# A change to a kernel

A Trainium2 kernel in raw Bass. Each change is traced through the code before it is run; then its result is given, and at the end why.

## The inputs

The reference program's inputs, by name, type and shape:

~~~text
x: float32 [128, 64, 128]
ctx_1024: float32 [128, 64, 128]
L0_attn_Wq: float32 [128, 128]
L0_attn_Wk: float32 [128, 128]
L0_attn_Wv: float32 [128, 128]
L0_attn_Wo: float32 [128, 128]
L0_attn_bo: float32 [128]
L0_ffn_gate: float32 [128, 8]
L0_ffn_experts_w1: float32 [8, 128, 512]
L0_ffn_experts_w2: float32 [8, 512, 128]
L0_ffn_experts_w3: float32 [8, 128, 512]
~~~

## The kernel

This version passes the check below. Parts that the changes do not touch are left out, as marked.

~~~python
from contextlib import ExitStack
import numpy as np
import concourse.bass as bass
from concourse import mybir
from concourse.alu_op_type import AluOpType as ALU
ACT = mybir.ActivationFunctionType
AX = mybir.AxisListType
F32 = mybir.dt.float32
BF16 = mybir.dt.bfloat16
I32 = mybir.dt.int32
U32 = mybir.dt.uint32
P = 128
S = 64
NH = 16
HD = 8
UNROLL = 4
RING = 4
ROW = P + 2
EPS = 1e-5
def constants(n_tok, n_exp):
    p = np.arange(P)
    b, t = p // S, p % S
# ... lines 23 to 33 left out
    parts = {
# ... lines 35 to 42 left out
        "iota_e": np.broadcast_to(np.arange(n_exp), (P, n_exp)),
        "base_e": np.broadcast_to(np.arange(n_exp) * (n_tok + P), (P, n_exp)),
        "lane": p[:, None],
        "spare_id": (n_tok + p)[:, None],
        "ids": p[:, None] + P * np.arange(n_tok // P)[None, :],
        "tile_no": np.broadcast_to(np.arange(2 * n_tok // P + n_exp), (P, 2 * n_tok // P + n_exp)),
    }
    where, at = {}, 0
# ... lines 51 to 56 left out
class Item:
    def __init__(self, eng, i, snaps, off):
        self.eng, self.i, self.snaps, self.off = eng, i, snaps, off
    def slot(self, n):
        return self.off % n
    def number(self, lo=0, hi=None):
        return self.off if self.i is None else self.i * UNROLL + self.off
    def count(self, back=0):
        n = self.off + 1 - back
        if self.i is None:
            return n
        key = (UNROLL, n)
        if key not in self.snaps:
            self.snaps[key] = self.eng.snap(self.i * UNROLL + n)
        return self.snaps[key]
    def ring_count(self, per, back=0):
        n = (self.off - back) // RING + 1
        if self.i is None:
            return per * n
        key = (per, n)
        if key not in self.snaps:
            self.snaps[key] = self.eng.snap((self.i + n) * per)
        return self.snaps[key]
def wait(item, sem, back=0):
    if item.i is None and item.off + 1 - back <= 0:
        return
    item.eng.wait_ge(sem, item.count(back))
def wait_ring(item, sems, back=0, per=16):
    if item.i is None and item.off - back < 0:
        return
    item.eng.wait_ge(sems[(item.off - back) % RING], item.ring_count(per, back))
def run_steps(eng, n, first, lags, body):
    def alone(s):
        body(lambda lag: Item(eng, None, None, s - lag) if 0 <= s - lag < n else None)
    for s in range(first):
        alone(s)
    if n > first:
        with eng.Fori(0, (n - first) // UNROLL) as i:
            snaps = {}
            for k in range(UNROLL):
                body(lambda lag, k=k: Item(eng, i, snaps, first + k - lag))
    for s in range(n, n + lags):
        alone(s)
def build(nc, x, ctx, w_qkv, wo_by_token, bo, gate, w1, w3, w2, table, where, out):
    n_tok = x.shape[0]
    n_exp, inner = w1.shape[0], w1.shape[2]
    n_chunk = inner // P
    n_duo = n_tok // (2 * P)
    region = n_tok + P
    n_tiles = 2 * n_tok // P + n_exp
    A_FIRST, A_LAGS = 12, 5
    B_FIRST, B_LAGS = 4, 3
    C_SLICES = 4
    n_chunks_c = n_tok // P // C_SLICES
    C_FIRST, C_LAGS = 4, 1
    assert (n_duo - A_FIRST) % UNROLL == 0 and (n_tiles - B_FIRST) % UNROLL == 0
    xs = nc.dram_tensor("routed_rows", [n_exp * region + P, ROW], F32).ap()
    acc = nc.dram_tensor("residual_sum", [n_tok + P, P], F32).ap()
    x_duos = x.rearrange("(n u p) d -> n p u d", u=2, p=P)
    ctx_duos = ctx.rearrange("(n u p) d -> n p u d", u=2, p=P)
    acc_duos = acc[0:n_tok, :].rearrange("(n u p) d -> n p u d", u=2, p=P)
    acc_rows = acc[0:n_tok, :].rearrange("(p n) d -> p n d", p=P)
    out_rows = out.rearrange("(p n) d -> p n d", p=P)
    with ExitStack() as stack:
        def sb(name, shape, dt=F32):
            return stack.enter_context(nc.sbuf_tensor(name, [P, *shape], dt))
        def ps(name, n):
            return stack.enter_context(nc.psum_tensor(name, [P, n], F32))
        def sem(name):
            return stack.enter_context(nc.semaphore(name))
        def ring_sem(name):
            return [sem(f"{name}{i}") for i in range(RING)]
        tab = sb("tab", [table.shape[1]])
        def const(name):
            a, b = where[name]
            return tab[:, a:b]
        ident, tri = const("ident"), const("tri")
# ... lines 134 to 137 left out
        w1_sb = sb("w1_sb", [n_exp * inner])
        w3_sb = sb("w3_sb", [n_exp * inner])
        w2_sb = sb("w2_sb", [n_exp * inner])
        before_bf = sb("before_bf", [P], BF16)
        ones_bf = sb("ones_bf", [P], BF16)
        eps_c = sb("eps_c", [8])
        half_c = sb("half_c", [8])
        pad_rows = sb("pad_rows", [ROW])
        x_sb, ctx_sb = sb("x_sb", [RING, 2, P]), sb("ctx_sb", [RING, 2, P])
        x_t = sb("x_t", [2, 2, P])
        qkv = sb("qkv", [2, 2, 3 * P])
        prod_qk = sb("prod_qk", [2, HD, NH * NH])
# ... lines 150 to 153 left out
        prod_ev = sb("prod_ev", [2, NH, HD, NH])
# ... lines 155 to 169 left out
        xe = sb("xe", [RING, 2, 2, ROW])
# ... lines 171 to 181 left out
        n_t, cum = sb("n_t", [n_exp]), sb("cum", [n_exp])
        t_ge, t_exp, t_prev, t_base, t_dif = (sb(n, [n_tiles]) for n in ("t_ge", "t_exp", "t_prev", "t_base", "t_dif"))
        tile_exp, tile_base = sb("tile_exp", [n_tiles], I32), sb("tile_base", [n_tiles], I32)
        xg = sb("xg", [RING, ROW])
        xg_t = sb("xg_t", [2, P])
        sil = sb("sil", [2, inner])
        hid = sb("hid", [2, inner])
        hid_t = sb("hid_t", [2, inner])
        yw = sb("yw", [RING, P])
        tok_i = sb("tok_i", [RING, 1], I32)
        fin = sb("fin", [RING, C_SLICES, P])
        fstat, fmv = sb("fstat", [2, C_SLICES, 6]), sb("fmv", [2, C_SLICES, 2])
        fve, frs = sb("fve", [2, C_SLICES]), sb("frs", [2, C_SLICES])
        XT, SC, YY, TR = ps("XT", 512), ps("SC", 512), ps("YY", 512), ps("TR", 512)
        QKV, KV = ps("QKV", 1024), ps("KV", 1024)
        qkv_ps = QKV[:, :].rearrange("p (u c) -> p u c", u=2)[:, :, 0:3 * P]
        YT, Y = YY[:, 0:2 * P], YY[:, 2 * P:4 * P]
        X2T, LG, RANK = TR[:, 0:2 * P], TR[:, 256:256 + 2 * n_exp], TR[:, 288:288 + 3 * n_exp]
        tab_in, small_in, big_in = sem("tab_in"), sem("small_in"), sem("big_in")
        consts_ready, pool_consts = sem("consts_ready"), sem("pool_consts")
# ... lines 202 to 209 left out
        m_ready, sm_ready, den_ready, rden_ready, oraw_ready, on_ready = (
            sem(n) for n in ("m_ready", "sm_ready", "den_ready", "rden_ready", "oraw_ready", "on_ready"))
# ... lines 212 to 216 left out
        x1_ready, x2_ready, dn_ready, w1_ready, w2_ready = (
            sem(n) for n in ("x1_ready", "x2_ready", "dn_ready", "w1_ready", "w2_ready"))
# ... lines 219 to 222 left out
            sem(n) for n in ("xka_ready", "xkb_ready", "xk_ready", "kv_ready", "id_ready", "ev_ready"))
        ve1_ready, rs1_ready, ve2_ready, rs2_ready = (
            sem(n) for n in ("ve1_ready", "rs1_ready", "ve2_ready", "rs2_ready"))
        x_in, ctx_in, acc_out, routed_out = (ring_sem(n) for n in ("x_in", "ctx_in", "acc_out", "routed_out"))
        chain, padi_ready, table_ready, pads_out = sem("chain"), sem("padi_ready"), sem("table_ready"), sem("pads_out")
        spare_out = sem("spare_out")
        xg_in, added = ring_sem("xg_in"), ring_sem("added")
        xgt_done, gu_done, ht_done, down_done = (sem(n) for n in ("xgt_done", "gu_done", "ht_done", "down_done"))
        xgt_ready, sil_ready, ht_ready = (sem(n) for n in ("xgt_ready", "sil_ready", "ht_ready"))
        hid_ready, yw_ready, tok_ready = (sem(n) for n in ("hid_ready", "yw_ready", "tok_ready"))
        fin_in, fin_out = ring_sem("fin_in"), ring_sem("fin_out")
        fstat_ready, fmv_ready, fve_ready, frs_ready, fout_ready = (
            sem(n) for n in ("fstat_ready", "fmv_ready", "fve_ready", "frs_ready", "fout_ready"))
        marks = sb("marks", [6])
        marked = [sem(f"marked{n}") for n in range(6)]
        def stand(it, n):
            wait(it, marked[n], 1)
            if n < 4:
                it.eng.memset(marks[:, n:n + 1], 0.0).then_inc(marked[n], 1)
            else:
                it.eng.tensor_tensor(marks[:, n:n + 1], half_c[:, 0:1], half_c[:, 0:1], ALU.add).then_inc(marked[n], 1)
        def swapped(ap):
            return couples(ap)[:, :, ::-1]
        def couples(ap):
            return ap.rearrange("p (e w) -> p e w", w=2)
        def twice(ap):
            return ap.unsqueeze(1).to_broadcast([P, 2, ap.shape[1]])
        block = stack.enter_context(nc.Block())
        @block.sync
        def _(eng):
            eng.dma_start(tab[:, :], table).then_inc(tab_in, 16)
            eng.dma_start(w_qkv_sb[:, :], w_qkv).then_inc(small_in, 16)
            eng.dma_start(wo_sb[:, :, :], wo_by_token).then_inc(small_in, 16)
            eng.dma_start(bo_sb[:, :], bo).then_inc(small_in, 16)
            eng.dma_start(gate_sb[:, :], gate).then_inc(small_in, 16)
            eng.wait_ge(consts_ready, 1)
            eng.dma_start(acc[n_tok:n_tok + P, :], pad_rows[:, 0:P]).then_inc(spare_out, 16)
            def step(at):
                if z := at(0):
                    wait(z, res1_ready, RING)
                    eng.dma_start(x_sb[:, z.slot(RING), :, :], x_duos[z.number()]).then_inc(x_in[z.slot(RING)], 16)
                    wait(z, kv_ready, RING)
                    eng.dma_start(ctx_sb[:, z.slot(RING), :, :], ctx_duos[z.number()]).then_inc(ctx_in[z.slot(RING)], 16)
                if e := at(5):
                    wait(e, x2_ready)
                    eng.dma_start(acc_duos[e.number()], xe[:, e.slot(RING), :, 0, 0:P]).then_inc(acc_out[e.slot(RING)], 16)
            run_steps(eng, n_duo, A_FIRST, A_LAGS, step)
            for r in range(RING):
                eng.wait_ge(routed_out[r], 64 * n_duo // RING)
                eng.wait_ge(acc_out[r], 16 * n_duo // RING)
            eng.wait_ge(pads_out, 16 * (n_exp + 1))
            eng.wait_ge(spare_out, 16)
            eng.wait_ge(table_ready, 1)
            def load_tile(at):
                if t := at(0):
                    row = eng.value_load(tile_base[0:1, bass.ds(t.number(), 1)], min_val=0, max_val=n_exp * region)
                    wait(t, yw_ready, RING)
                    wait(t, tok_ready, RING)
                    eng.dma_start(xg[:, t.slot(RING), :], xs[bass.ds(row, P), :]).then_inc(xg_in[t.slot(RING)], 16)
            run_steps(eng, n_tiles, B_FIRST, 0, load_tile)
            for r in range(RING):
                eng.wait_ge(added[r], 16 * n_tiles // RING)
            def last_norm(at):
                if c := at(0):
                    wait_ring(c, fin_out, RING)
                    eng.dma_start(fin[:, c.slot(RING), :, :],
                                  acc_rows[:, bass.ds(c.number() * C_SLICES, C_SLICES), :]).then_inc(fin_in[c.slot(RING)], 16)
                if c := at(1):
                    wait(c, fout_ready)
                    eng.dma_start(out_rows[:, bass.ds(c.number() * C_SLICES, C_SLICES), :],
                                  fin[:, c.slot(RING), :, :]).then_inc(fin_out[c.slot(RING)], 16)
            run_steps(eng, n_chunks_c, C_FIRST, C_LAGS, last_norm)
            for r in range(RING):
                eng.wait_ge(fin_out[r], 16 * n_chunks_c // RING)
        @block.tensor
        def _(eng):
            eng.wait_ge(tab_in, 16)
            eng.wait_ge(small_in, 16 * 4)
            eng.wait_ge(consts_ready, 1)
            def step(at):
                z, a, b, c, d = (at(lag) for lag in range(5))
                if z:
                    wait_ring(z, x_in)
                    wait(z, xt_ready, 1)
                    for u in range(2):
                        mm = eng.transpose(XT[:, P * u:P * u + P], x_sb[:, z.slot(RING), u, :], ident)
                    mm.then_inc(xt_done, 1)
                if d:
                    wait(d, x2_ready)
                    wait(d, posf_ready, 1)
                    wait(d, cnt_ready, 1)
# ... lines 314 to 336 left out
                def kv_sums(n):
                    if n < 2:
                        wait(c, kvp_ready[n + 2], 1)
                    else:
                        wait(c, kvp_ready[n - 2])
                    eng.matmul(KV[:, 512 * (n % 2):512 * (n % 2) + 512], tri,
                               kv[:, c.slot(2), n // 2, 512 * (n % 2):512 * (n % 2) + 512],
                               start=True, stop=True).then_inc(kv_done[n], 1)
# ... lines 345 to 363 left out
                if d:
# ... lines 365 to 370 left out
                    for u in range(2):
                        mm = eng.matmul(RANK[:, 2 * n_exp:3 * n_exp], ones_bf[:, :], o[:, u, :],
                                        start=(u == 0), stop=(u == 1), skip_group_check=True)
                    mm.then_inc(rank_done, 1)
            run_steps(eng, n_duo, A_FIRST, A_LAGS, step)
            eng.wait_ge(big_in, 16 * (2 + n_chunk))
            eng.wait_ge(table_ready, 1)
            eng.wait_ge(pos_ready, n_duo)
            G = [QKV[:, 0:512], QKV[:, 512:1024]]
            U = [KV[:, 0:512], KV[:, 512:1024]]
            HT = [XT, SC]
            def tile_step(at):
                if t := at(0):
                    wait_ring(t, xg_in)
                    wait(t, xgt_ready, 1)
                    eng.transpose(TR[:, 0:P], xg[:, t.slot(RING), 0:P], ident).then_inc(xgt_done, 1)
                if t := at(2):
                    wait(t, hid_ready)
                    wait(t, ht_ready, 2)
                    for n in range(n_chunk):
                        mm = eng.transpose(HT[t.slot(2)][:, P * n:P * n + P], hid[:, t.slot(2), P * n:P * n + P], ident)
                    mm.then_inc(ht_done, 1)
                if t := at(1):
                    ex_no = eng.value_load(tile_exp[0:1, bass.ds(t.number(), 1)], min_val=0, max_val=n_exp - 1)
                    wait(t, xgt_ready)
                    wait(t, sil_ready, 2)
                    wait(t, hid_ready, 2)
                    cols = bass.ds(ex_no * inner, inner)
                    eng.matmul(G[t.slot(2)], xg_t[:, t.slot(2), :], w1_sb[:, cols], start=True, stop=True)
                    eng.matmul(U[t.slot(2)], xg_t[:, t.slot(2), :], w3_sb[:, cols],
                               start=True, stop=True).then_inc(gu_done, 1)
                if t := at(2):
                    ex_no = eng.value_load(tile_exp[0:1, bass.ds(t.number(), 1)], min_val=0, max_val=n_exp - 1)
                    wait(t, ht_ready)
                    wait(t, yw_ready, 1)
                    for n in range(n_chunk):
                        mm = eng.matmul(YY[:, 0:P], hid_t[:, t.slot(2), P * n:P * n + P],
                                        w2_sb[:, bass.ds(ex_no * inner + P * n, P)],
                                        start=(n == 0), stop=(n == n_chunk - 1))
                    mm.then_inc(down_done, 1)
            run_steps(eng, n_tiles, B_FIRST, B_LAGS, tile_step)
        @block.scalar
        def _(eng):
            eng.dma_start(w1_sb[:, :].rearrange("p (e i) -> p e i", e=n_exp), w1.rearrange("e h i -> h e i")).then_inc(big_in, 16)
            eng.dma_start(w3_sb[:, :].rearrange("p (e i) -> p e i", e=n_exp), w3.rearrange("e h i -> h e i")).then_inc(big_in, 16)
            w2_v = w2.rearrange("e (n p) h -> n p e h", p=P)
            w2_s = w2_sb[:, :].rearrange("p (e n h) -> p e n h", e=n_exp, n=n_chunk)
# ... lines 418 to 421 left out
            def step(at):
                z, a, b, d = (at(lag) for lag in (0, 1, 2, 4))
                if z:
                    wait(z, xt_done)
                    wait(z, qkv_done, 2)
                    eng.copy(x_t[:, z.slot(2), :, :].rearrange("p u t -> p (u t)"), XT[:, 0:2 * P]).then_inc(xt_ready, 1)
                if d:
                    wait(d, x2t_done)
                    wait(d, logit_done, 2)
                    eng.copy(x2_t[:, d.slot(2), :, :].rearrange("p u t -> p (u t)"), X2T).then_inc(x2t_ready, 1)
                if z:
                    wait(z, qkv_done)
                    wait(z, ev_ready, 2)
                    wait(z, qk_ready[1], 2)
                    eng.copy(qkv[:, z.slot(2), :, :], qkv_ps).then_inc(qkv_ready, 1)
                if b:
                    wait(b, on_ready)
                    wait(b, yt_done, 1)
                    for g in range(P // NH):
                        ins = eng.activation(o_g[:, :, :, g, :], o_n[:, b.slot(2), :, :, :], ACT.Copy,
                                             scale=const("group")[:, g:g + 1])
                    ins.then_inc(og_ready, 1)
                if a:
                    wait(a, sm_ready)
                    wait(a, ev_ready, 2)
                    wait(a, den_ready, 2)
                    eng.activation(e_sb[:, a.slot(2), :, :], s_m[:, :, :], ACT.Exp, scale=float(HD) ** -0.5).then_inc(e_ready, 1)
                if d:
                    wait(d, dlt_ready)
                    wait(d, w2_ready, 2)
                    eng.activation(ex[:, d.slot(2), :], dlt[:, d.slot(2), :], ACT.Exp).then_inc(ex_ready, 1)
                if b:
                    wait(b, yt_done)
                    wait(b, y_done, 1)
                    for u in range(2):
                        ins = eng.activation(y_t[:, u, :].rearrange("p (b h g) -> p b g h", b=2, h=NH),
                                             YT[:, P * u:P * u + P].rearrange("p (b g h) -> p b g h", b=2, h=NH),
                                             ACT.Identity, bias=bo_sb[:, :])
                    ins.then_inc(yt_ready, 1)
            run_steps(eng, n_duo, A_FIRST, A_LAGS, step)
            G = [QKV[:, 0:512], QKV[:, 512:1024]]
            HT = [XT, SC]
            def tile_step(at):
                if t := at(0):
                    wait(t, xgt_done)
                    wait(t, gu_done, 2)
                    eng.copy(xg_t[:, t.slot(2), :], TR[:, 0:P]).then_inc(xgt_ready, 1)
                if t := at(2):
                    wait(t, ht_done)
                    wait(t, down_done, 2)
                    eng.copy(hid_t[:, t.slot(2), :], HT[t.slot(2)][:, :]).then_inc(ht_ready, 1)
                if t := at(1):
                    wait(t, gu_done)
                    wait(t, hid_ready, 2)
                    eng.activation(sil[:, t.slot(2), :], G[t.slot(2)], ACT.Silu).then_inc(sil_ready, 1)
            run_steps(eng, n_tiles, B_FIRST, B_LAGS, tile_step)
        @block.vector
        def _(eng):
            eng.memset(ones_bf[:, :], 1.0)
            eng.memset(pad_rows[:, 0:P + 1], 0.0)
            eng.wait_ge(tab_in, 16)
            eng.tensor_copy(pad_rows[:, P + 1:ROW], const("spare_id"))
            eng.tensor_copy(before_bf[:, :], const("before"))
            eng.tensor_copy(cnt[:, :], const("base_e")).then_inc(consts_ready, 1)
            eng.wait_ge(consts_ready, 1)
            def statistics(it, mark, res, stat, mv, res_ready, stat_ready, mv_ready, used):
                s = it.slot(2)
# ... lines 489 to 499 left out
            def step(at):
                a, b, c, d = (at(lag) for lag in (1, 2, 3, 4))
                if a:
# ... lines 503 to 505 left out
                    for u in range(2):
                        q = qkv[:, s, u, 0:P].rearrange("p (d i) -> p d i", i=NH)
                        k = qkv[:, s, u, P:2 * P].rearrange("p (d j) -> p d j", j=NH)
                        eng.tensor_tensor(prod_qk[:, u, :, :].rearrange("p d (i j) -> p d i j", j=NH),
                                          q.unsqueeze(3).to_broadcast([P, HD, NH, NH]),
                                          k.unsqueeze(2).to_broadcast([P, HD, NH, NH]), ALU.mult).then_inc(qk_ready[u], 1)
                if c:
                    s = c.slot(2)
# ... lines 514 to 519 left out
                if d:
                    s = d.slot(2)
                    wait(d, rs2_ready)
                    wait_ring(d, routed_out, RING, 64)
                    wait_ring(d, acc_out, RING)
                    wait(d, x2t_done, RING)
                    for u in range(2):
                        ins = eng.tensor_scalar(xe[:, d.slot(RING), u, :, 0:P],
                                                res2[:, s, u, :].unsqueeze(1).to_broadcast([P, 2, P]),
                                                mv2[:, s, u, 0:1], rs2[:, s, u:u + 1], ALU.subtract, ALU.mult)
                    ins.then_inc(x2_ready, 1)
                if c:
                    s = c.slot(2)
                    wait(c, x1_ready)
                    wait(c, xq_ready, 1)
                    eng.tensor_tensor(xq_a[:, :, :], x1[:, s, :, :], twice(const("cq")), ALU.mult).then_inc(xqa_ready, 1)
                    for u in range(2):
                        ins = eng.tensor_tensor(couples(xq_b[:, u, :]), swapped(x1[:, s, u, :]), couples(const("sq")), ALU.mult)
# ... lines 538 to 540 left out
                    wait(c, kvp_ready[3], 1)
                    eng.tensor_tensor(xq[:, :, :], xq_a[:, :, :], xq_b[:, :, :], ALU.add).then_inc(xq_ready, 1)
                if b:
                    s = b.slot(2)
# ... lines 545 to 644 left out
                if d:
# ... lines 646 to 649 left out
                    eng.tensor_tensor(posf[:, :, :], RANK[:, 0:2 * n_exp].rearrange("p (u e) -> p u e", u=2),
                                      twice(cnt[:, :]), ALU.add).then_inc(posf_ready, 1)
                    wait(d, posf_ready)
                    eng.tensor_tensor(cnt[:, :], RANK[:, 2 * n_exp:3 * n_exp], cnt[:, :], ALU.add).then_inc(cnt_ready, 1)
                    wait(d, pos_ready, 1)
                    eng.tensor_tensor(posw[:, :, :, :], oh[:, s, :, :, :],
                                      posf[:, :, :].unsqueeze(2).to_broadcast([P, 2, 2, n_exp]), ALU.mult).then_inc(posw_ready, 1)
                    wait(d, posw_ready)
                    wait_ring(d, routed_out, RING, 64)
                    with nc.allow_low_precision(reason="whole numbers below 2**24"):
                        eng.tensor_reduce(pos[:, d.slot(RING), :], posw[:, :, :, :].rearrange("p u k e -> p (u k) e"),
                                          AX.X, ALU.add).then_inc(pos_ready, 1)
            run_steps(eng, n_duo, A_FIRST, A_LAGS, step)
            links = [0]
            def link(ins):
                links[0] += 1
                ins.then_inc(chain, 1)
                eng.wait_ge(chain, links[0])
            eng.wait_ge(cnt_ready, n_duo)
            link(eng.tensor_scalar(pad_f[:, :], cnt[:, :], const("lane"), None, ALU.add))
            eng.tensor_copy(pad_i[:, :], pad_f[:, :]).then_inc(padi_ready, 1)
            one = slice(0, 1)
            link(eng.tensor_tensor(c_cnt[one, :], cnt[one, :], const("base_e")[one, :], ALU.subtract))
            link(eng.tensor_scalar(c_int[one, :], c_cnt[one, :], float(P - 1), None, ALU.add))
# ... lines 674 to 688 left out
            link(eng.scalar_tensor_tensor(out=t_base[one, :], in0=t_prev[one, :], scalar=float(P), in1=t_base[one, :],
                                          op0=ALU.mult, op1=ALU.add))
            link(eng.tensor_scalar(t_ge[one, :], no, cum[one, n_exp - 1:n_exp], None, ALU.is_ge))
            link(eng.tensor_scalar(t_dif[one, :], t_base[one, :], -1.0, float(n_exp * region), ALU.mult, ALU.add))
            link(eng.tensor_tensor(t_dif[one, :], t_dif[one, :], t_ge[one, :], ALU.mult))
            link(eng.tensor_tensor(t_base[one, :], t_base[one, :], t_dif[one, :], ALU.add))
            link(eng.tensor_copy(tile_base[one, :], t_base[one, :]))
            eng.tensor_copy(tile_exp[one, :], t_exp[one, :]).then_inc(table_ready, 1)
            U = [KV[:, 0:512], KV[:, 512:1024]]
            def tile_step(at):
                if t := at(2):
                    wait(t, down_done)
                    wait_ring(t, added, RING)
                    s = t.slot(RING)
                    eng.tensor_scalar(yw[:, s, :], YY[:, 0:P], xg[:, s, P:P + 1], None, ALU.mult).then_inc(yw_ready, 1)
                    eng.tensor_copy(tok_i[:, s, :], xg[:, s, P + 1:ROW]).then_inc(tok_ready, 1)
                if t := at(1):
                    wait(t, sil_ready)
                    wait(t, ht_done, 2)
                    eng.tensor_tensor(hid[:, t.slot(2), :], U[t.slot(2)], sil[:, t.slot(2), :], ALU.mult).then_inc(hid_ready, 1)
            run_steps(eng, n_tiles, B_FIRST, B_LAGS, tile_step)
            def last_norm(at):
                if c := at(0):
                    s = c.slot(2)
                    wait_ring(c, fin_in)
                    wait(c, fmv_ready, 2)
                    for n in range(C_SLICES):
                        ins = eng.bn_stats(fstat[:, s, n, :], fin[:, c.slot(RING), n, :])
                    ins.then_inc(fstat_ready, 1)
                    wait(c, fstat_ready)
                    wait(c, fout_ready, 2)
                    stand(c, 3)
                    for n in range(C_SLICES):
                        ins = eng.bn_aggr(fmv[:, s, n, :], fstat[:, s, n, :])
                    ins.then_inc(fmv_ready, 1)
                if c := at(1):
                    s = c.slot(2)
                    wait(c, frs_ready)
                    for n in range(C_SLICES):
                        ins = eng.tensor_scalar(fin[:, c.slot(RING), n, :], fin[:, c.slot(RING), n, :],
                                                fmv[:, s, n, 0:1], frs[:, s, n:n + 1], ALU.subtract, ALU.mult)
                    ins.then_inc(fout_ready, 1)
            run_steps(eng, n_chunks_c, C_FIRST, C_LAGS, last_norm)
        @block.gpsimd
        def _(eng):
# ... lines 734 to 737 left out
            def rstd(it, mv, ve, rs, mv_ready, ve_ready, rs_ready, used):
                s = it.slot(2)
                wait(it, mv_ready)
                wait(it, rs_ready, 2)
                eng.tensor_tensor(ve[:, s, :], mv[:, s, :, 1], eps_c[:, 0:2], ALU.add).then_inc(ve_ready, 1)
                wait(it, ve_ready)
                wait(it, used, 2)
                eng.tensor_tensor(rs[:, s, :], ve[:, s, :], half_c[:, 0:2], ALU.pow).then_inc(rs_ready, 1)
            def step(at):
                a, b, c, d, e = (at(lag) for lag in (1, 2, 3, 4, 5))
                if c:
                    rstd(c, mv1, ve1, rs1, mv1_ready, ve1_ready, rs1_ready, x1_ready)
                if d:
                    rstd(d, mv2, ve2, rs2, mv2_ready, ve2_ready, rs2_ready, x2_ready)
                if b:
                    wait_ring(b, ctx_in)
                    cs = ctx_sb[:, b.slot(RING), :, :]
                    wait(b, xk_ready, 1)
                    eng.tensor_tensor(xk_a[:, :, :], cs, twice(const("ck")), ALU.mult).then_inc(xka_ready, 1)
                    for u in range(2):
                        ins = eng.tensor_tensor(couples(xk_b[:, u, :]), swapped(cs[:, u, :]), couples(const("sk")), ALU.mult)
                    ins.then_inc(xkb_ready, 1)
                    wait(b, xka_ready)
                    wait(b, xkb_ready)
                    wait(b, kv_ready, 1)
                    eng.tensor_tensor(xk[:, :, :], xk_a[:, :, :], xk_b[:, :, :], ALU.add).then_inc(xk_ready, 1)
                    wait(b, xk_ready)
                    wait(b, kv_done[3], 2)
                    for u in range(2):
                        ins = eng.tensor_tensor(
                            kv[:, b.slot(2), u, :].rearrange("p (h j i) -> p h j i", j=HD, i=HD),
                            xk[:, u, :].rearrange("p (h i) -> p h i", i=HD).unsqueeze(2).to_broadcast([P, NH, HD, HD]),
                            cs[:, u, :].rearrange("p (h j) -> p h j", j=HD).unsqueeze(3).to_broadcast([P, NH, HD, HD]),
                            ALU.mult)
                    ins.then_inc(kv_ready, 1)
                if e:
                    r = e.slot(RING)
                    wait(e, w2_ready)
                    eng.tensor_copy(xe[:, r, :, :, P + 1],
                                    const("ids")[:, bass.ds(e.number() * 2, 2)].unsqueeze(2).to_broadcast([P, 2, 2])
                                    ).then_inc(id_ready, 1)
                    wait(e, pos_ready)
                    wait(e, id_ready)
                    stand(e, 4)
                    for n in range(4):
                        eng.indirect_dma_start(out=xs, out_offset=bass.IndirectOffsetOnAxis(ap=pos[:, r, n:n + 1], axis=0),
                                               in_=xe[:, r, n // 2, n % 2, :], in_offset=None).then_inc(routed_out[r], 16)
                if a:
                    s = a.slot(2)
                    wait(a, e_ready)
                    wait(a, oraw_ready, 1)
                    for u in range(2):
                        ins = eng.tensor_tensor(
                            prod_ev[:, u, :, :, :],
                            e_sb[:, s, u, :].rearrange("p (i j) -> p i j", j=NH).unsqueeze(2).to_broadcast([P, NH, HD, NH]),
                            qkv[:, s, u, 2 * P:3 * P].rearrange("p (d j) -> p d j", j=NH).unsqueeze(1).to_broadcast([P, NH, HD, NH]),
                            ALU.mult)
                    ins.then_inc(ev_ready, 1)
            run_steps(eng, n_duo, A_FIRST, A_LAGS, step)
            eng.wait_ge(padi_ready, 1)
            for n in range(n_exp):
                eng.indirect_dma_start(out=xs, out_offset=bass.IndirectOffsetOnAxis(ap=pad_i[:, n:n + 1], axis=0),
                                       in_=pad_rows[:, :], in_offset=None).then_inc(pads_out, 16)
            eng.dma_start(xs[n_exp * region:n_exp * region + P, :], pad_rows[:, :]).then_inc(pads_out, 16)
            for r in range(RING):
                eng.wait_ge(acc_out[r], 16 * n_duo // RING)
            eng.wait_ge(spare_out, 16)
            def add_tile(at):
                if t := at(3):
                    s = t.slot(RING)
                    wait(t, yw_ready)
                    wait(t, tok_ready)
                    wait_ring(t, added, 1)
                    stand(t, 5)
                    eng.indirect_dma_start(out=acc, out_offset=bass.IndirectOffsetOnAxis(ap=tok_i[:, s, :], axis=0),
                                           in_=yw[:, s, :], in_offset=None, compute_op=ALU.add).then_inc(added[s], 16)
            run_steps(eng, n_tiles, B_FIRST, B_LAGS, add_tile)
            def last_norm(at):
                if c := at(0):
                    s = c.slot(2)
                    wait(c, fmv_ready)
                    wait(c, frs_ready, 2)
                    eng.tensor_tensor(fve[:, s, :], fmv[:, s, :, 1], eps_c[:, 0:C_SLICES], ALU.add).then_inc(fve_ready, 1)
                    wait(c, fve_ready)
                    wait(c, fout_ready, 2)
                    eng.tensor_tensor(frs[:, s, :], fve[:, s, :], half_c[:, 0:C_SLICES], ALU.pow).then_inc(frs_ready, 1)
            run_steps(eng, n_chunks_c, C_FIRST, C_LAGS, last_norm)
def kernel(x, ctx_1024, L0_attn_Wq, L0_attn_Wk, L0_attn_Wv, L0_attn_Wo, L0_attn_bo, L0_ffn_gate,
# ... lines 826 to 829 left out
    n_tok = shape[0] * shape[1]
    n_exp = L0_ffn_experts_w1.shape[0]
# ... lines 832 to 848 left out
    aps = {n: nc.dram_tensor(n, a.shape, mybir.dt.from_np(a.dtype), kind="ExternalInput").ap() for n, a in arrays.items()}
    out = nc.dram_tensor("out", (n_tok, P), F32, kind="ExternalOutput").ap()
# ... lines 851 to 854 left out
~~~

## The check

Each version is built for the chip and then run in the instruction-level simulator with its race detector on. The run must end, and the outputs must be finite and agree with the reference within bounds. A version can fail by a data race, a semaphore race, a deadlock, NaN or inf, wrong values, a read of memory that it has not written, or a refusal by the build. The simulator fills memory that was never written with NaN and refuses most reads of bytes that still belong to an earlier tile.

## Change 1, to the kernel above

~~~diff
--- before.py
+++ after.py
@@ -43,8 +43,8 @@
         "iota_e": np.broadcast_to(np.arange(n_exp), (P, n_exp)),
         "base_e": np.broadcast_to(np.arange(n_exp) * (n_tok + P), (P, n_exp)),
         "lane": p[:, None],
-        "spare_id": (n_tok + p)[:, None],
-        "ids": p[:, None] + P * np.arange(n_tok // P)[None, :],
+        "spare_id": (2 * n_tok + p)[:, None],
+        "ids": 2 * p[:, None] + 2 * P * (np.arange(2 * n_tok // P) // 2) + np.arange(2 * n_tok // P) % 2,
         "tile_no": np.broadcast_to(np.arange(2 * n_tok // P + n_exp), (P, 2 * n_tok // P + n_exp)),
     }
     where, at = {}, 0
@@ -105,17 +105,16 @@
     region = n_tok + P
     n_tiles = 2 * n_tok // P + n_exp
     A_FIRST, A_LAGS = 12, 5
-    B_FIRST, B_LAGS = 4, 3
+    B_FIRST, B_LAGS = 8, 3
     C_SLICES = 4
     n_chunks_c = n_tok // P // C_SLICES
-    C_FIRST, C_LAGS = 4, 1
+    C_FIRST, C_LAGS = 4, 2
     assert (n_duo - A_FIRST) % UNROLL == 0 and (n_tiles - B_FIRST) % UNROLL == 0
     xs = nc.dram_tensor("routed_rows", [n_exp * region + P, ROW], F32).ap()
-    acc = nc.dram_tensor("residual_sum", [n_tok + P, P], F32).ap()
+    halves = nc.dram_tensor("token_halves", [2 * n_tok + P, P], F32).ap()
     x_duos = x.rearrange("(n u p) d -> n p u d", u=2, p=P)
     ctx_duos = ctx.rearrange("(n u p) d -> n p u d", u=2, p=P)
-    acc_duos = acc[0:n_tok, :].rearrange("(n u p) d -> n p u d", u=2, p=P)
-    acc_rows = acc[0:n_tok, :].rearrange("(p n) d -> p n d", p=P)
+    half_rows = halves[0:2 * n_tok, :].rearrange("(p n k) d -> p n k d", p=P, k=2)
     out_rows = out.rearrange("(p n) d -> p n d", p=P)
     with ExitStack() as stack:
         def sb(name, shape, dt=F32):
@@ -184,12 +183,14 @@
         tile_exp, tile_base = sb("tile_exp", [n_tiles], I32), sb("tile_base", [n_tiles], I32)
         xg = sb("xg", [RING, ROW])
         xg_t = sb("xg_t", [2, P])
-        sil = sb("sil", [2, inner])
-        hid = sb("hid", [2, inner])
-        hid_t = sb("hid_t", [2, inner])
+        stage_b = prod_qk[:, :, :, :].rearrange("p u d i -> p (u d i)")
+        sil, hid, hid_t = (stage_b[:, n * 2 * inner:(n + 1) * 2 * inner].rearrange("p (s i) -> p s i", s=2)
+                           for n in range(3))
+        xh = sb("xh", [2, P])
         yw = sb("yw", [RING, P])
         tok_i = sb("tok_i", [RING, 1], I32)
-        fin = sb("fin", [RING, C_SLICES, P])
+        fin = prod_ev[:, :, :, :, :].rearrange("p u i d j -> p (u i d j)").rearrange(
+            "p (r n k d) -> p r n k d", r=RING, n=C_SLICES, k=2)
         fstat, fmv = sb("fstat", [2, C_SLICES, 6]), sb("fmv", [2, C_SLICES, 2])
         fve, frs = sb("fve", [2, C_SLICES]), sb("frs", [2, C_SLICES])
         XT, SC, YY, TR = ps("XT", 512), ps("SC", 512), ps("YY", 512), ps("TR", 512)
@@ -223,16 +224,16 @@
             sem(n) for n in ("xka_ready", "xkb_ready", "xk_ready", "kv_ready", "id_ready", "ev_ready"))
         ve1_ready, rs1_ready, ve2_ready, rs2_ready = (
             sem(n) for n in ("ve1_ready", "rs1_ready", "ve2_ready", "rs2_ready"))
-        x_in, ctx_in, acc_out, routed_out = (ring_sem(n) for n in ("x_in", "ctx_in", "acc_out", "routed_out"))
+        x_in, ctx_in, routed_out = (ring_sem(n) for n in ("x_in", "ctx_in", "routed_out"))
         chain, padi_ready, table_ready, pads_out = sem("chain"), sem("padi_ready"), sem("table_ready"), sem("pads_out")
-        spare_out = sem("spare_out")
-        xg_in, added = ring_sem("xg_in"), ring_sem("added")
-        xgt_done, gu_done, ht_done, down_done = (sem(n) for n in ("xgt_done", "gu_done", "ht_done", "down_done"))
-        xgt_ready, sil_ready, ht_ready = (sem(n) for n in ("xgt_ready", "sil_ready", "ht_ready"))
+        xg_in, half_out = ring_sem("xg_in"), ring_sem("half_out")
+        xgt_done, g_done, u_done, ht_done, down_done = (
+            sem(n) for n in ("xgt_done", "g_done", "u_done", "ht_done", "down_done"))
+        xgt_ready, sil_ready, ht_ready, xh_ready = (sem(n) for n in ("xgt_ready", "sil_ready", "ht_ready", "xh_ready"))
         hid_ready, yw_ready, tok_ready = (sem(n) for n in ("hid_ready", "yw_ready", "tok_ready"))
         fin_in, fin_out = ring_sem("fin_in"), ring_sem("fin_out")
-        fstat_ready, fmv_ready, fve_ready, frs_ready, fout_ready = (
-            sem(n) for n in ("fstat_ready", "fmv_ready", "fve_ready", "frs_ready", "fout_ready"))
+        fsum_ready, fstat_ready, fmv_ready, fve_ready, frs_ready, fout_ready = (
+            sem(n) for n in ("fsum_ready", "fstat_ready", "fmv_ready", "fve_ready", "frs_ready", "fout_ready"))
         marks = sb("marks", [6])
         marked = [sem(f"marked{n}") for n in range(6)]
         def stand(it, n):
@@ -255,42 +256,36 @@
             eng.dma_start(wo_sb[:, :, :], wo_by_token).then_inc(small_in, 16)
             eng.dma_start(bo_sb[:, :], bo).then_inc(small_in, 16)
             eng.dma_start(gate_sb[:, :], gate).then_inc(small_in, 16)
-            eng.wait_ge(consts_ready, 1)
-            eng.dma_start(acc[n_tok:n_tok + P, :], pad_rows[:, 0:P]).then_inc(spare_out, 16)
             def step(at):
                 if z := at(0):
                     wait(z, res1_ready, RING)
                     eng.dma_start(x_sb[:, z.slot(RING), :, :], x_duos[z.number()]).then_inc(x_in[z.slot(RING)], 16)
                     wait(z, kv_ready, RING)
                     eng.dma_start(ctx_sb[:, z.slot(RING), :, :], ctx_duos[z.number()]).then_inc(ctx_in[z.slot(RING)], 16)
-                if e := at(5):
-                    wait(e, x2_ready)
-                    eng.dma_start(acc_duos[e.number()], xe[:, e.slot(RING), :, 0, 0:P]).then_inc(acc_out[e.slot(RING)], 16)
             run_steps(eng, n_duo, A_FIRST, A_LAGS, step)
             for r in range(RING):
                 eng.wait_ge(routed_out[r], 64 * n_duo // RING)
-                eng.wait_ge(acc_out[r], 16 * n_duo // RING)
             eng.wait_ge(pads_out, 16 * (n_exp + 1))
-            eng.wait_ge(spare_out, 16)
             eng.wait_ge(table_ready, 1)
             def load_tile(at):
                 if t := at(0):
                     row = eng.value_load(tile_base[0:1, bass.ds(t.number(), 1)], min_val=0, max_val=n_exp * region)
                     wait(t, yw_ready, RING)
                     wait(t, tok_ready, RING)
+                    wait(t, xh_ready, RING)
                     eng.dma_start(xg[:, t.slot(RING), :], xs[bass.ds(row, P), :]).then_inc(xg_in[t.slot(RING)], 16)
             run_steps(eng, n_tiles, B_FIRST, 0, load_tile)
             for r in range(RING):
-                eng.wait_ge(added[r], 16 * n_tiles // RING)
+                eng.wait_ge(half_out[r], 16 * n_tiles // RING)
             def last_norm(at):
                 if c := at(0):
                     wait_ring(c, fin_out, RING)
-                    eng.dma_start(fin[:, c.slot(RING), :, :],
-                                  acc_rows[:, bass.ds(c.number() * C_SLICES, C_SLICES), :]).then_inc(fin_in[c.slot(RING)], 16)
-                if c := at(1):
+                    eng.dma_start(fin[:, c.slot(RING), :, :, :],
+                                  half_rows[:, bass.ds(c.number() * C_SLICES, C_SLICES), :, :]).then_inc(fin_in[c.slot(RING)], 16)
+                if c := at(2):
                     wait(c, fout_ready)
                     eng.dma_start(out_rows[:, bass.ds(c.number() * C_SLICES, C_SLICES), :],
-                                  fin[:, c.slot(RING), :, :]).then_inc(fin_out[c.slot(RING)], 16)
+                                  fin[:, c.slot(RING), :, 0, :]).then_inc(fin_out[c.slot(RING)], 16)
             run_steps(eng, n_chunks_c, C_FIRST, C_LAGS, last_norm)
             for r in range(RING):
                 eng.wait_ge(fin_out[r], 16 * n_chunks_c // RING)
@@ -380,25 +375,18 @@
             U = [KV[:, 0:512], KV[:, 512:1024]]
             HT = [XT, SC]
             def tile_step(at):
+                if t := at(1):
+                    ex_no = eng.value_load(tile_exp[0:1, bass.ds(t.number(), 1)], min_val=0, max_val=n_exp - 1)
+                    cols = bass.ds(ex_no * inner, inner)
+                    wait(t, xgt_ready)
+                    wait(t, sil_ready, 2)
+                    eng.matmul(G[t.slot(2)], xg_t[:, t.slot(2), :], w1_sb[:, cols], start=True, stop=True).then_inc(g_done, 1)
+                    wait(t, hid_ready, 2)
+                    eng.matmul(U[t.slot(2)], xg_t[:, t.slot(2), :], w3_sb[:, cols], start=True, stop=True).then_inc(u_done, 1)
                 if t := at(0):
                     wait_ring(t, xg_in)
                     wait(t, xgt_ready, 1)
                     eng.transpose(TR[:, 0:P], xg[:, t.slot(RING), 0:P], ident).then_inc(xgt_done, 1)
-                if t := at(2):
-                    wait(t, hid_ready)
-                    wait(t, ht_ready, 2)
-                    for n in range(n_chunk):
-                        mm = eng.transpose(HT[t.slot(2)][:, P * n:P * n + P], hid[:, t.slot(2), P * n:P * n + P], ident)
-                    mm.then_inc(ht_done, 1)
-                if t := at(1):
-                    ex_no = eng.value_load(tile_exp[0:1, bass.ds(t.number(), 1)], min_val=0, max_val=n_exp - 1)
-                    wait(t, xgt_ready)
-                    wait(t, sil_ready, 2)
-                    wait(t, hid_ready, 2)
-                    cols = bass.ds(ex_no * inner, inner)
-                    eng.matmul(G[t.slot(2)], xg_t[:, t.slot(2), :], w1_sb[:, cols], start=True, stop=True)
-                    eng.matmul(U[t.slot(2)], xg_t[:, t.slot(2), :], w3_sb[:, cols],
-                               start=True, stop=True).then_inc(gu_done, 1)
                 if t := at(2):
                     ex_no = eng.value_load(tile_exp[0:1, bass.ds(t.number(), 1)], min_val=0, max_val=n_exp - 1)
                     wait(t, ht_ready)
@@ -408,6 +396,12 @@
                                         w2_sb[:, bass.ds(ex_no * inner + P * n, P)],
                                         start=(n == 0), stop=(n == n_chunk - 1))
                     mm.then_inc(down_done, 1)
+                if t := at(1):
+                    wait(t, hid_ready)
+                    wait(t, ht_ready, 2)
+                    for n in range(n_chunk):
+                        mm = eng.transpose(HT[t.slot(2)][:, P * n:P * n + P], hid[:, t.slot(2), P * n:P * n + P], ident)
+                    mm.then_inc(ht_done, 1)
             run_steps(eng, n_tiles, B_FIRST, B_LAGS, tile_step)
         @block.scalar
         def _(eng):
@@ -462,18 +456,21 @@
             G = [QKV[:, 0:512], QKV[:, 512:1024]]
             HT = [XT, SC]
             def tile_step(at):
+                if t := at(1):
+                    wait_ring(t, xg_in)
+                    wait(t, yw_ready, 2)
+                    eng.mul(xh[:, t.slot(2), :], xg[:, t.slot(RING), 0:P], 0.5).then_inc(xh_ready, 1)
+                    wait(t, g_done)
+                    wait(t, hid_ready, 2)
+                    eng.activation(sil[:, t.slot(2), :], G[t.slot(2)], ACT.Silu).then_inc(sil_ready, 1)
                 if t := at(0):
                     wait(t, xgt_done)
-                    wait(t, gu_done, 2)
+                    wait(t, u_done, 2)
                     eng.copy(xg_t[:, t.slot(2), :], TR[:, 0:P]).then_inc(xgt_ready, 1)
-                if t := at(2):
+                if t := at(1):
                     wait(t, ht_done)
                     wait(t, down_done, 2)
                     eng.copy(hid_t[:, t.slot(2), :], HT[t.slot(2)][:, :]).then_inc(ht_ready, 1)
-                if t := at(1):
-                    wait(t, gu_done)
-                    wait(t, hid_ready, 2)
-                    eng.activation(sil[:, t.slot(2), :], G[t.slot(2)], ACT.Silu).then_inc(sil_ready, 1)
             run_steps(eng, n_tiles, B_FIRST, B_LAGS, tile_step)
         @block.vector
         def _(eng):
@@ -521,7 +518,6 @@
                     s = d.slot(2)
                     wait(d, rs2_ready)
                     wait_ring(d, routed_out, RING, 64)
-                    wait_ring(d, acc_out, RING)
                     wait(d, x2t_done, RING)
                     for u in range(2):
                         ins = eng.tensor_scalar(xe[:, d.slot(RING), u, :, 0:P],
@@ -696,24 +692,27 @@
             eng.tensor_copy(tile_exp[one, :], t_exp[one, :]).then_inc(table_ready, 1)
             U = [KV[:, 0:512], KV[:, 512:1024]]
             def tile_step(at):
-                if t := at(2):
-                    wait(t, down_done)
-                    wait_ring(t, added, RING)
-                    s = t.slot(RING)
-                    eng.tensor_scalar(yw[:, s, :], YY[:, 0:P], xg[:, s, P:P + 1], None, ALU.mult).then_inc(yw_ready, 1)
-                    eng.tensor_copy(tok_i[:, s, :], xg[:, s, P + 1:ROW]).then_inc(tok_ready, 1)
                 if t := at(1):
+                    wait(t, u_done)
                     wait(t, sil_ready)
                     wait(t, ht_done, 2)
                     eng.tensor_tensor(hid[:, t.slot(2), :], U[t.slot(2)], sil[:, t.slot(2), :], ALU.mult).then_inc(hid_ready, 1)
+                if t := at(2):
+                    s = t.slot(RING)
+                    wait(t, down_done)
+                    wait(t, xh_ready)
+                    wait_ring(t, half_out, RING)
+                    eng.scalar_tensor_tensor(out=yw[:, s, :], in0=YY[:, 0:P], scalar=xg[:, s, P:P + 1], in1=xh[:, t.slot(2), :],
+                                             op0=ALU.mult, op1=ALU.add).then_inc(yw_ready, 1)
+                    eng.tensor_copy(tok_i[:, s, :], xg[:, s, P + 1:ROW]).then_inc(tok_ready, 1)
             run_steps(eng, n_tiles, B_FIRST, B_LAGS, tile_step)
             def last_norm(at):
-                if c := at(0):
+                if c := at(1):
                     s = c.slot(2)
-                    wait_ring(c, fin_in)
+                    wait(c, fsum_ready)
                     wait(c, fmv_ready, 2)
                     for n in range(C_SLICES):
-                        ins = eng.bn_stats(fstat[:, s, n, :], fin[:, c.slot(RING), n, :])
+                        ins = eng.bn_stats(fstat[:, s, n, :], fin[:, c.slot(RING), n, 0, :])
                     ins.then_inc(fstat_ready, 1)
                     wait(c, fstat_ready)
                     wait(c, fout_ready, 2)
@@ -721,12 +720,12 @@
                     for n in range(C_SLICES):
                         ins = eng.bn_aggr(fmv[:, s, n, :], fstat[:, s, n, :])
                     ins.then_inc(fmv_ready, 1)
-                if c := at(1):
+                if c := at(2):
                     s = c.slot(2)
                     wait(c, frs_ready)
                     for n in range(C_SLICES):
-                        ins = eng.tensor_scalar(fin[:, c.slot(RING), n, :], fin[:, c.slot(RING), n, :],
-                                                fmv[:, s, n, 0:1], frs[:, s, n:n + 1], ALU.subtract, ALU.mult)
+                        y = fin[:, c.slot(RING), n, 0, :]
+                        ins = eng.tensor_scalar(y, y, fmv[:, s, n, 0:1], frs[:, s, n:n + 1], ALU.subtract, ALU.mult)
                     ins.then_inc(fout_ready, 1)
             run_steps(eng, n_chunks_c, C_FIRST, C_LAGS, last_norm)
         @block.gpsimd
@@ -774,7 +773,7 @@
                     r = e.slot(RING)
                     wait(e, w2_ready)
                     eng.tensor_copy(xe[:, r, :, :, P + 1],
-                                    const("ids")[:, bass.ds(e.number() * 2, 2)].unsqueeze(2).to_broadcast([P, 2, 2])
+                                    const("ids")[:, bass.ds(e.number() * 4, 4)].rearrange("p (u k) -> p u k", k=2)
                                     ).then_inc(id_ready, 1)
                     wait(e, pos_ready)
                     wait(e, id_ready)
@@ -799,21 +798,21 @@
                 eng.indirect_dma_start(out=xs, out_offset=bass.IndirectOffsetOnAxis(ap=pad_i[:, n:n + 1], axis=0),
                                        in_=pad_rows[:, :], in_offset=None).then_inc(pads_out, 16)
             eng.dma_start(xs[n_exp * region:n_exp * region + P, :], pad_rows[:, :]).then_inc(pads_out, 16)
-            for r in range(RING):
-                eng.wait_ge(acc_out[r], 16 * n_duo // RING)
-            eng.wait_ge(spare_out, 16)
-            def add_tile(at):
+            def scatter_tile(at):
                 if t := at(3):
                     s = t.slot(RING)
                     wait(t, yw_ready)
                     wait(t, tok_ready)
-                    wait_ring(t, added, 1)
                     stand(t, 5)
-                    eng.indirect_dma_start(out=acc, out_offset=bass.IndirectOffsetOnAxis(ap=tok_i[:, s, :], axis=0),
-                                           in_=yw[:, s, :], in_offset=None, compute_op=ALU.add).then_inc(added[s], 16)
-            run_steps(eng, n_tiles, B_FIRST, B_LAGS, add_tile)
+                    eng.indirect_dma_start(out=halves, out_offset=bass.IndirectOffsetOnAxis(ap=tok_i[:, s, :], axis=0),
+                                           in_=yw[:, s, :], in_offset=None).then_inc(half_out[s], 16)
+            run_steps(eng, n_tiles, B_FIRST, B_LAGS, scatter_tile)
             def last_norm(at):
                 if c := at(0):
+                    wait_ring(c, fin_in)
+                    y = fin[:, c.slot(RING), :, :, :]
+                    eng.tensor_tensor(y[:, :, 0, :], y[:, :, 0, :], y[:, :, 1, :], ALU.add).then_inc(fsum_ready, 1)
+                if c := at(1):
                     s = c.slot(2)
                     wait(c, fmv_ready)
                     wait(c, frs_ready, 2)
~~~

### Trace

1. The hunks, in order.
 - Constants: `spare_id` becomes 2·n_tok+p; `ids` gets two columns per token tile.
 - Sizes: `B_FIRST` 4→8, `C_LAGS` 1→2; DRAM `acc` gives way to `halves` of 2·n_tok+128 rows, viewed as `half_rows`.
 - Buffers: `sil`, `hid`, `hid_t` become views of `prod_qk`, `fin` a view of `prod_ev`; `xh` is new.
 - Semaphores: `acc_out`, `spare_out`, `added`, `gu_done` go; `half_out`, `g_done`, `u_done`, `xh_ready`, `fsum_ready` come.
 - Sync: the spare-row store and the acc stores go; `xh_ready` is waited on before reuse of `xg`; `fin` holds both halves; stores move to lag 2.
 - Tensor: the G and U matmuls come first, the `hid` transposes move to lag 1.
 - Scalar: `mul` into `xh`; new order.
 - Vector: the `acc_out` wait goes; `scalar_tensor_tensor` makes `yw`; the norm shifts by one lag.
 - GpSimd: ids come from four columns; a plain scatter replaces the accumulate and its `wait_ring(t, added, 1)`; a sum of halves is added.

2. Ids. Column j holds 2p + 256·(j//2) + j%2, which is 2·token + k for token tile j//2. Duo e reads columns 4e..4e+3 as (u k): e=0 gives tiles 0,0,1,1 with k 0,1,0,1, and e=1 starts at column 4, tile 2. The shape [P,2,2] matches `xe[:, r, :, :, P + 1]`. Every token has two distinct rows in `halves`, written by its two routed copies, so rows 0..2·n_tok-1 are covered once. Each half gets 0.5·x plus the weighted expert result, and their sum is the old residual sum.

3. Views. `prod_qk` has 2·8·256 = 4096 floats per partition. `HT[t.slot(2)][:, :]` copied into `hid_t` makes inner 512, so the three views take 3·1024 = 3072. `prod_ev` has 2·16·8·16 = 4096 and `fin` needs 4·4·2·128 = 4096. Could an old reader still use them? `sil` is first written after `g_done`, and PE waits for `table_ready` and `pos_ready` at n_duo first, at the end of the routing work. `fin` is loaded after every `half_out`, later still. SBUF use shrinks apart from `xh` and the id columns.

4. Does the new tile order deadlock? Step 0: PE transposes tile 0, scalar copies `xg_t`. Step 1: PE has `xgt_ready` for 0, runs G and U, transposes tile 1, then waits `hid_ready` for 0. Scalar at step 1 does `xh` and Silu of 0 after `g_done`, and vector makes `hid` from `u_done` and `sil_ready`; PE then transposes and scalar copies `hid_t`. Step 2: down of tile 0 needs `ht_ready` of 0, already produced. At a middle step s=10, down(8) needs `yw_ready` for 7, made by vector at step 9 after down(7) at PE step 9. Scalar `xh`(9) needs `yw_ready` for 7 too. No cycle appears. The drain steps use plain items; last down is n_tiles-1 at s=n_tiles+1.

5. Reuse in stage B. `xg_t` is overwritten after `u_done` two back; matmuls complete in order, so G has read it as well. G waits `sil_ready` two back, U waits `hid_ready` two back, `hid` waits `ht_done`, `hid_t` waits `down_done`, and HT waits `ht_ready`. YY waits `yw_ready` one back. G and U are separate banks by slot, and XT and SC are separate tensors. `xh` slot t%2 waits `yw_ready` two back, the only reader. `xg` slots now also wait `xh_ready` four back.

6. Operands of the new instruction: in0 is `YY` in PSUM, in1 `xh` and the scalar in SBUF. The Trainium skill allows one PSUM tensor input per VectorE instruction, and there is exactly one. GpSimd's sum touches SBUF only. Scalar `mul` is SBUF to SBUF.

7. Counts with B_FIRST=8: loop items have off = 8+k-lag, so lag 2 back 4 gives off-back from 2 to 5, ring counts i+1 or i+2, all positive. n_tiles-8 and n_tiles-4 have the same remainder by 4. For `half_out`, tile t+4 increments only after `yw`(t+4), which follows the vector wait for tile t on that ring entry; no two tiles share an in-flight semaphore.

8. Final norm. GpSimd step s sums chunk s after `fin_in`, then takes rstd of s-1 after `fmv_ready`; vector step s does statistics of s-1 after `fsum_ready`, then normalises s-2 after `frs_ready` from GpSimd step s-1. Sync stores s-2 and loads s after `fin_out` of s-4, whose store was issued at step s-2. Loop offs at lag 2 start at 2 and at lag 1 at 3, so back 2 gives a count of 2. `fin` slots and both halves are released through that chain.

9. Removed waits. The `acc_out` waits guarded DMA reads of `xe` and rows of `acc`; both uses are gone. `spare_out` guarded initial zeros that nothing reads now. `wait_ring(t, added, 1)` did a different job: it held scatter t until scatter t-1 had landed. Are all scatter targets disjoint without it?

10. Real rows are disjoint by step 2. Pad rows carry `spare_id` 2·n_tok+p. Total rows over all tiles are 2·n_tok + 128·n_exp, with 2·n_tok real ones, so 128·n_exp pad rows are scattered to only 128 spare rows: with more than one expert, different tiles must write the same spare rows. Tiles at or past `cum`'s last entry take `t_base` n_exp·region, the same all-pad block of `xs`; two such tiles t and t+1 write all of `halves[2n_tok:2n_tok+128]` each. A partly filled expert tile also writes some of them.

11. What orders scatter t and t+1? `yw_ready` and `tok_ready` for t+1 come from vector, which waits `half_out` only four back. `stand(t, 5)` orders a mark instruction, not a DMA. Both leave on the GpSimd queue, and the Trainium skill states that two DMAs through the same engine or queue are not ordered; the completion semaphore is the ordering. No wait on `half_out` of t precedes scatter t+1, so the two writes to the spare rows are unordered. They hold equal values, 0·y + 0.5·0 = 0, and `half_rows` stops at 2·n_tok, so no output changes.

12. Is a detector that resolves addresses consistent with the passing code? The four routed scatters per duo are also issued with no wait between them, onto `xs`, but their positions are distinct, as are the pad blocks past each expert's count. They show that the whole `xs` extent cannot be charged to each scatter; they do not show that equal rows would be accepted.

13. Weighing. Data flow, counts, aliasing and operands hold. The one fault is a DRAM write-write overlap on the spare rows between neighbouring tile scatters, left open by the removed `wait_ring(t, added, 1)`. It harms no value, so the forecast rests on the detector seeing indirect DRAM writes by row and counting equal-valued writes. A data race is forecast, with real doubt; otherwise the version should pass.

Verdict before the run: it fails with a data race (chance of passing: 46 in 100).

### Result

The version failed with a data race.

~~~text
RaceCondition: Single-core race (core 0)
WRITE(token_halves) without proper synchronization with prior op WRITE(token_halves) that updates half_out2 to 528, but this WRITE only waited on half_out2 >= 512. Both are SDMA packets (numbered per (queue, engine) ring, over the whole run, in the order their producers registered them): prior is packet #267 on SWDGE queue 0 (qPoolDynamic) engine 11; current is packet #268 on SWDGE queue 0 (qPoolDynamic) engine 0: different SDMA engines of one queue, and nothing but a waited semaphore orders packets across engines. Remedy: wait the earlier DMA's semaphore before issuing the later one, or keep  [cut]
Prior Instruction I-6337 :  PL DMACopy out=[dt.float32@token_halves_set:[[128, 16512], [1, 128]]] in=[dt.float32@yw_set+256:[[512, 128], [1, 128]], dt.int32@tok_i_set+2:[[4, 128], [1, 1]], R[Pool_last_index_6335]] queue=qPoolDynamic mode=Copy oob_is_err=True cce_op=AluOpType.bypass single_packet=False ant_dge_precooked=False  update:S[half_out2]+=16
Current Instruction I-6346 :  PL DMACopy out=[dt.float32@token_halves_set:[[128, 16512], [1, 128]]] in=[dt.float32@yw_set+384:[[512, 128], [1, 128]], dt.int32@tok_i_set+3:[[4, 128], [1, 1]], R[Pool_last_index_6344]] queue=qPoolDynamic mode=Copy oob_is_err=True cce_op=AluOpType.bypass single_packet=False ant_dge_precooked=False  update:S[half_out3]+=16
~~~

## Trying a fix

Steps 10 and 11 found it. `half_out2` at 528 is the 33rd scatter of slot 2, tile 130; the current write, tile 131, knows only 512, tile 126. The cut message's remedy fits: restore the previous-scatter wait, on `half_out`, for every tile that shares spare rows.

~~~diff
--- before.py
+++ after.py
@@ -804,4 +804,5 @@
                     wait(t, yw_ready)
                     wait(t, tok_ready)
+                    wait_ring(t, half_out, 1)
                     stand(t, 5)
                     eng.indirect_dma_start(out=halves, out_offset=bass.IndirectOffsetOnAxis(ap=tok_i[:, s, :], axis=0),
~~~

Each scatter now waits for the full count of the one before, so every earlier write to the spare rows has landed, across all engines. In the loop the offsets less one run from 4 to 7, which gives count 16(i+2), right for tiles 4 to 7. Scatter t-1 never depends on scatter t, so no cycle arises. What remains is a second fault hidden behind this one, in the final norm or the aliased buffers; the traced chains make that unlikely. Chance of passing: 88 in 100.

The patched version passed the check.

The run confirms that waiting for the previous scatter's `half_out` removes the reported race; the patched version was not run on a chip. "Each scatter now waits" is true from tile 1 on, as tile 0 has none before it. The wait adds more order than needed: tiles with real rows alone are disjoint, yet lose the overlap that the change opened. Separate spare rows for the tiles are another place to mend.

## Why change 1 failed

The rule, from the message and the Trainium skill, is that sharing a queue does not order a DMA's write after an earlier DMA's write; a waited completion semaphore does. Before the change, `wait_ring(t, added, 1)` supplied that for the shared spare rows.

By the code the checker alone objects: both writes put zeros into spare rows that `half_rows`, a view of `halves[0:2 * n_tok, :]`, leaves out. The patch therefore changes no output and only quiets the check. On a chip this was not run.

The trace in hindsight. Steps 9 to 11 hold and decided it: the removed wait, the shared spare rows, and `half_out` waited on only four back.

The result bears on step 12's doubt: the early scatters pass without a report, which suits a detector that resolves the indirect rows, and by step 11's arithmetic it counts writes of equal value. Step 3 leans on left-out readers of `prod_qk` and `prod_ev`; the reported race does not touch them. Step 10 named both tail and all-pad tiles; the message does not say which pair met, though a tail then an all-pad tile is likely.

To carry over. When a scatter's wait on the previous scatter goes, check that every row is distinct across the scatters that no other wait orders; the checker counts dummy rows that nothing reads too.
